# A change to a kernel

A Trainium2 kernel in raw Bass. Each change is traced through the code before it is run; then its result is given, and at the end why.

## The inputs

From the reference program:

~~~python
kernel_name = 'mk_pixart_seq_d2_seqx_r4_bc50b8'
~~~

The reference program's inputs, by name, type and shape:

~~~text
x: float32 [16, 128, 256]
cond_1024: float32 [16, 256]
ctx_1024: float32 [16, 128, 256]
L0_xcond_w_ada: float32 [256, 2304]
L0_xcond_b_ada: float32 [2304]
L0_xcond_w_qkv: float32 [256, 768]
L0_xcond_b_qkv: float32 [768]
L0_xcond_w_so: float32 [256, 256]
L0_xcond_b_so: float32 [256]
L0_xcond_w_q: float32 [256, 256]
L0_xcond_b_q: float32 [256]
L0_xcond_w_kv: float32 [256, 512]
L0_xcond_b_kv: float32 [512]
L0_xcond_w_co: float32 [256, 256]
L0_xcond_b_co: float32 [256]
L0_xcond_w_m1: float32 [256, 2048]
L0_xcond_b_m1: float32 [2048]
L0_xcond_w_m2: float32 [1024, 256]
L0_xcond_b_m2: float32 [256]
L1_xcond_Wq: float32 [256, 256]
L1_xcond_bq: float32 [256]
L1_xcond_Wkv: float32 [256, 512]
L1_xcond_bkv: float32 [512]
L1_xcond_Wp: float32 [256, 256]
L1_xcond_bp: float32 [256]
L1_xcond_Wss_q: float32 [256, 512]
L1_xcond_bss_q: float32 [512]
L1_xcond_Wss_kv: float32 [256, 512]
L1_xcond_bss_kv: float32 [512]
~~~

## The kernel

This version passes the check below. Parts that the changes do not touch are left out, as marked.

~~~python
from contextlib import ExitStack
import concourse.bass as bass
from concourse import mybir
F32 = mybir.dt.float32
ALU = mybir.AluOpType
ACT = mybir.ActivationFunctionType
AX = mybir.AxisListType
P = 128
B = 16
C = 256
CK = C // P
H = 16
D = C // H
HC = P // D
HID = 1024
HB = HID // P
SLOTS = 4
ITERS = B // SLOTS
QH = 4
PHASES = 3 * SLOTS
UNITS = PHASES * (H // QH)
RING = 6
FILLS = PHASES // RING
GONE = -(2.0 ** 127)
SELF, CROSS, LAST, MLP, CTX = range(5)
LNS = {SELF: 1e-6, CROSS: 1e-6, MLP: 1e-6, LAST: 1e-5, CTX: 1e-5}
NMOD = 4 * len(LNS)
NBIAS = 18 + 4 + 4 + 4 + 2 + 2 + 2 + 2 + 16
SCORE_AHEAD, TURN_LAG, SUM_LAG, O_LAG = 1, 3, 4, 5
SCORE_BANKS, TURN_BANKS, DENSE_BANKS = 3, 2, 2
EARLY, ON_TIME, LATE = range(3)
def dve_order(part):
    if part[0] in ("norm", "glu"):
        return EARLY
    return LATE if part[0] == "kv" or part[0] == "q" and part[1] != LAST else ON_TIME
PLAN, AHEAD = {}, {}
def _put(step, *part):
    if step < 0:
        AHEAD.setdefault(step + UNITS, []).append(part)
    else:
        PLAN.setdefault(step, []).append(part)
# ... lines 42 to 56 left out
STEPS = range(-SCORE_AHEAD, max(max(PLAN), UNITS + O_LAG - 1) + 1)
DENSE_USES = {"q": 1, "kv": 1, "turn": 1, "turn_ctx": 1, "out": 1, "up": 2}
NTH, COUNT = {}, {}
# ... lines 60 to 70 left out
DENSE, DENSE_FIRST, N_DENSE, N_FIRST = {}, {}, 0, 0
# ... lines 72 to 85 left out
GATE = {SELF: 0, CROSS: 1, MLP: 2}
N_OUT = COUNT["out"]
WEIGHTS = {("out", SELF): ("so",), ("kv", CROSS): ("kv",), ("q", CROSS): ("q",), ("out", CROSS): ("co",),
           ("up", 0): ("m1",), ("out", MLP): ("m2",), ("kv", LAST): ("lkv",), ("q", LAST): ("lq",),
           ("out", LAST): ("lp",)}
SCALED = {("q", CROSS): 2, ("q", LAST): 3}
KV_ORDER = [part[1:] for part in sorted((q for q in NTH if q[0] == "kv"), key=NTH.get)]
QUERY_BIAS = {SELF: 26, CROSS: 30, LAST: 34}
KEY_BIAS = {SELF: 28, CROSS: 32, LAST: 36}
def block_kernel(nc, a, out):
    with ExitStack() as ctx:
        def sb(name, *shape):
            return ctx.enter_context(nc.sbuf_tensor(name, list(shape), F32))
        def bank(name):
            return ctx.enter_context(nc.psum_tensor(name, [P, 512], F32))
        def sem(name):
            return ctx.enter_context(nc.semaphore(name))
# ... lines 103 to 111 left out
        l_p = sb("l_p", P, CK, C)
        w_query = {SELF: w_qkv[:, :, 0:C], CROSS: w_q[:], LAST: l_q[:]}
        w_key = {SELF: w_qkv[:, :, C:2 * C], CROSS: w_kv[:, :, 0:C], LAST: l_kv[:, :, 0:C]}
        w_value = {SELF: w_qkv[:, :, 2 * C:3 * C], CROSS: w_kv[:, :, C:2 * C], LAST: l_kv[:, :, C:2 * C]}
        w_out = {SELF: w_so, CROSS: w_co, LAST: l_p}
        b_value = sb("b_value", P, 3, C)
        b_out = sb("b_out", P, 4, C)
# ... lines 119 to 128 left out
        ctx_in = sb("ctx_in", P, SLOTS, C)
        gates = sb("gates", P, SLOTS, 3 * C)
        x_mid = sb("x_mid", P, SLOTS, C)
        x_skip = sb("x_skip", P, SLOTS, C)
        gated = sb("gated", P, C)
        x_norm = sb("x_norm", P, 3, C)
        ln_stats = sb("ln_stats", P, 4, 6)
        ln_mv = sb("ln_mv", P, 4, 2)
        ln_var = sb("ln_var", P, 4, 1)
        ln_rstd = sb("ln_rstd", P, 4, 1)
        h_t = sb("h_t", P, SLOTS, CK, P)
        ctx_t = sb("ctx_t", P, 1, CK, P)
        ctx_norm_t = sb("ctx_norm_t", P, 3, CK, P)
        q_t = sb("q_t", P, RING, CK, P)
        k_t = sb("k_t", P, 3, CK, P)
        k_blocks = sb("k_blocks", P, RING, CK, HC, P)
        v_pad = sb("v_pad", P, RING, H // 2, 2, 32)
        neg_max = sb("neg_max", P, 4, QH)
        probs = sb("probs", P, 4, QH, P)
        left = sb("left", P, 4, QH, P)
        top8 = sb("top8", P, 2, QH, 8)
        probs_t = sb("probs_t", P, 3, QH, P)
        inv_sum = sb("inv_sum", P, CK, P)
        o_t = sb("o_t", P, CK, P)
        lin_a = sb("lin_a", P, 2, 4, P)
        tanh_a = sb("tanh_a", P, 2, 4, P)
        half_b = sb("half_b", P, 2, 4, P)
        glu = sb("glu", P, HB, P)
        gate_rows = glu[0:B].rearrange("p j t -> p (j t)")[:, 0:3 * C]
        gates_dram = nc.dram_tensor("gates_dram", (B, 3 * C), F32).ap()
        FIRST = 2
        arena = k_blocks[:, FIRST:].rearrange("p r c h t -> p (r c h t)")
        NADA = 9 * C
        w_ada = arena[:, 0:CK * NADA].rearrange("p (c n) -> p c n", c=CK)
        ss_q = arena[:, CK * NADA:CK * (NADA + 2 * C)].rearrange("p (c n) -> p c n", c=CK)
        ss_kv = arena[:, CK * (NADA + 2 * C):CK * (NADA + 4 * C)].rearrange("p (c n) -> p c n", c=CK)
        spare = arena[0:B, CK * (NADA + 4 * C):]
# ... lines 166 to 169 left out
        o_bank = bank("o_bank")
        dense_bank = [bank(f"dense_bank{n}") for n in range(DENSE_BANKS)]
        o_view = o_bank[:].rearrange("p (c k t) -> p c k t", c=CK, k=2)
        cond_loaded = sem("cond_loaded")
        ada_loaded = [sem(f"ada_loaded{k}") for k in range(3)]
# ... lines 175 to 207 left out
        v_ready = sem("v_ready")
        skip_part = sem("skip_part")
        skip_ready = sem("skip_ready")
        gated_done = sem("gated_done")
        x_done = sem("x_done")
        lin_a_done = sem("lin_a_done")
        tanh_done = sem("tanh_done")
        half_b_done = sem("half_b_done")
        silu_done = sem("silu_done")
        glu_done = sem("glu_done")
        dense_ready = sem("dense_ready")
        dense_free = [sem(f"dense_free{n}") for n in range(DENSE_BANKS)]
        scores_ready = sem("scores_ready")
        topk_step = sem("topk_step")
        scored = sem("scored")
        left_ready = sem("left_ready")
        probs_ready = sem("probs_ready")
        mask_done = sem("mask_done")
        top_ready = sem("top_ready")
        turned = sem("turned")
        probs_t_ready = sem("probs_t_ready")
        o_ready = sem("o_ready")
        inv_done = sem("inv_done")
        o_t_ready = sem("o_t_ready")
        block = ctx.enter_context(nc.Block())
        def phase_of(kind, s):
            return SLOTS * kind + s
        @block.sync
        def _(sp):
            def chunks(w):
                return w.rearrange("(c p) n -> p c n", p=P)
            def rows(v):
                return v.rearrange("(c p) -> c p", p=P)
            sp.dma_start(cond, a["cond_1024"]).then_inc(cond_loaded, 16)
            at = 0
            for v in (a["L0_xcond_b_ada"], a["L1_xcond_bss_q"], a["L1_xcond_bss_kv"],
                      a["L0_xcond_b_qkv"][0:2 * C], a["L0_xcond_b_q"], a["L0_xcond_b_kv"][0:C],
# ... lines 245 to 263 left out
            def place_k(part, i):
                r = phase_of(*part[1:]) % RING
                sp.wait_ge(k_ready, i * COUNT["kv"] + NTH[part] + 1)
                for h in range(HC):
                    rows_h = slice(D * h, D * h + D)
                    sp.dma_start(k_blocks[rows_h, r, :, h, :], k_t[rows_h, NTH[part] % 3]).then_inc(k_placed[r], 16)
            for s in range(FIRST, SLOTS):
                sp.dma_start(x_in[:, s, :], a["x"][s]).then_inc(x_loaded[s], 16)
            for s in range(SLOTS):
                sp.dma_start(ctx_in[:, s, :], a["ctx_1024"][s]).then_inc(ctx_loaded[s], 16)
            for key, dst, src in (("kv", w_kv, "L0_xcond_w_kv"), ("so", w_so, "L0_xcond_w_so"),
                                  ("q", w_q, "L0_xcond_w_q"), ("lq", l_q, "L1_xcond_Wq")):
                sp.dma_start(dst[:], chunks(a[src])).then_inc(w_loaded[key], 16)
            sp.wait_ge(blocks_zeroed, 1)
            for t in sorted(AHEAD):
# ... lines 279 to 281 left out
            for n, v in enumerate((a["L0_xcond_b_so"], a["L0_xcond_b_co"], a["L1_xcond_bp"],
                                   a["L0_xcond_b_m2"])):
                sp.dma_start(b_out[:, n, :], v.partition_broadcast(P)).then_inc(b_out_loaded, 16)
            for key, dst, src in (("lkv", l_kv, "L1_xcond_Wkv"),
                                  ("m1", w_m1, "L0_xcond_w_m1"), ("co", w_co, "L0_xcond_w_co"),
                                  ("m2", w_m2, "L0_xcond_w_m2"), ("lp", l_p, "L1_xcond_Wp")):
                sp.dma_start(dst[:], chunks(a[src])).then_inc(w_loaded[key], 16)
            sp.wait_ge(setup_dve, 9)
            sp.dma_start(gates_dram, gate_rows).then_inc(gates_stored, 16)
# ... lines 291 to 295 left out
            def body(i, more):
                for t in STEPS:
                    for part in PLAN.get(t, ()):
                        name, kind, s = part
                        nxt = (i + 1) * SLOTS + s
                        if name == "kv":
                            place_k(part, i)
                            if kind == CROSS and more:
                                sp.dma_start(ctx_in[:, s, :], a["ctx_1024"][nxt]).then_inc(ctx_loaded[s], 16)
                        if name == "out":
                            if kind == LAST or more:
                                sp.wait_ge(x_done, i * N_OUT + NTH[part] + 1)
                                sp.sem_inc(sp_passed, 1)
                            if kind == LAST:
                                sp.dma_start(out[i * SLOTS + s], x_mid[:, s, :]).then_inc(y_stored, 16)
                            if kind == SELF and more:
                                sp.dma_start(x_in[:, s, :], a["x"][nxt]).then_inc(x_loaded[s], 16)
                            if kind == MLP and more:
                                sp.dma_start(gates[:, s, :], gates_dram[nxt].partition_broadcast(P)).then_inc(gates_loaded[s], 16)
                    for part in AHEAD.get(t, ()) if more else ():
                        if part[0] == "kv":
                            place_k(part, i + 1)
                sp.wait_ge(y_stored, (i + 1) * 16 * SLOTS)
                sp.sem_inc(y_gone, 1)
            with sp.Fori(0, ITERS - 1) as i:
                body(i, True)
            body(ITERS - 1, False)
        @block.gpsimd
        def _(pool):
            nc.gpsimd.memset(ident[:], 0.0).then_inc(ident_step, 1)
            pool.wait_ge(ident_step, 1)
            nc.gpsimd.affine_select(out=ident[:], in_=ident[:], compare_op=ALU.not_equal, fill=1.0,
                                    base=0, pattern=[[-1, P]], channel_multiplier=1).then_inc(consts_ready, 1)
            nc.gpsimd.memset(minus_half[:], -0.5)
            nc.gpsimd.memset(v_pad[:], 0.0)
            nc.gpsimd.memset(one_cols[:], 0.0).then_inc(ident_step, 1)
            pool.wait_ge(ident_step, 2)
            nc.gpsimd.memset(one_cols[:, 0, 0:D], 1.0)
            nc.gpsimd.memset(one_cols[:, 1, D:2 * D], 1.0).then_inc(consts_ready, 1)
            nc.gpsimd.memset(k_blocks[:, 0:FIRST], 0.0).then_inc(blocks_zeroed, 1)
            def scale_query(kind):
                key, w = {SELF: "qkv", CROSS: "q", LAST: "lq"}[kind], w_query[kind]
                pool.wait_ge(w_loaded[key], 16)
                nc.gpsimd.tensor_scalar(w, w, 0.25, 1.0, ALU.mult, ALU.mult).then_inc(w_scaled, 1)
            pool.wait_ge(consts_ready, 2)
            scale_query(SELF)
            def dense_part(part, i, base, round_, n_dense):
                name, kind, s = part
                n = NTH[part]
                if name == "stats":
                    pool.wait_ge(stats_done, i * COUNT["stats"] + n + 1)
                    pool.sem_inc(pool_passed, 1)
                    nc.gpsimd.tensor_scalar(ln_var[:, n % 4], ln_mv[:, n % 4, 1:2], LNS[kind], 1.0,
                                            ALU.add, ALU.mult).then_inc(var_done, 1)
                    pool.wait_ge(var_done, i * COUNT["stats"] + n + 1)
                    nc.gpsimd.tensor_tensor(ln_rstd[:, n % 4], ln_var[:, n % 4], minus_half[:],
                                            ALU.pow).then_inc(rstd_done, 1)
                if name == "skip":
                    x_old = x_in if kind == SELF else x_mid
                    if kind == SELF:
                        pool.wait_ge(x_loaded[s], (i + 1) * 16)
                        pool.wait_ge(gates_loaded[s], (i + 1) * 16)
                    else:
                        before = {CROSS: SELF, MLP: CROSS, LAST: MLP}[kind]
                        pool.wait_ge(x_done, i * N_OUT + NTH["out", before, s] + 1)
                    bias = b_out[:, {SELF: 0, CROSS: 1, LAST: 2, MLP: 3}[kind], :]
                    if s == 0:
                        pool.wait_ge(b_out_loaded, 4 * 16)
                    if kind in GATE:
                        g = gates[:, s, GATE[kind] * C:(GATE[kind] + 1) * C]
                        nc.gpsimd.tensor_tensor(x_skip[:, s, :], bias, g, ALU.mult).then_inc(skip_part, 1)
                        m = n - sum(1 for q in PLAN_SKIPS_LAST if q < n)
                        pool.wait_ge(skip_part, i * (COUNT["skip"] - SLOTS) + m + 1)
                        bias = x_skip[:, s, :]
                    nc.gpsimd.tensor_tensor(x_skip[:, s, :], x_old[:, s, :], bias,
                                            ALU.add).then_inc(skip_ready, 1)
                if name == "glu":
                    pool.wait_ge(silu_done, i * COUNT["glu"] + n + 1)
                    pool.wait_ge(half_b_done, i * COUNT["glu"] + n + 1)
                    nc.gpsimd.tensor_tensor(glu[:, 4 * kind:4 * kind + 4], tanh_a[:, n % 2],
                                            half_b[:, n % 2], ALU.mult).then_inc(glu_done, 1)
            def dense_parts(i, t, more, early):
                for part in PLAN.get(t, ()):
                    if (part[0] in ("stats", "glu")) == early:
                        dense_part(part, i, i * N_DENSE, i * (N_DENSE // DENSE_BANKS),
                                   (DENSE if more else DENSE_LAST)[part])
                for part in AHEAD.get(t, ()) if more else ():
                    if (part[0] in ("stats", "glu")) == early:
                        dense_part(part, i + 1, i * N_DENSE, i * (N_DENSE // DENSE_BANKS), DENSE[part])
            def body(i, more):
                for t in STEPS:
                    dense_parts(i, t, more, True)
                    if 0 <= t < UNITS and SLOTS * 4 <= t < 2 * SLOTS * 4:
                        n = t - SLOTS * 4
                        pool.wait_ge(left_ready, i * 4 * SLOTS + n + 1)
                        pool.sem_inc(pool_passed, 1)
                        nc.gpsimd.tensor_scalar(left[:, t % 4], left[:, t % 4], GONE, None,
                                                ALU.is_equal).then_inc(mask_done, 1)
                        pool.wait_ge(mask_done, i * 4 * SLOTS + n + 1)
                        pool.wait_ge(probs_ready, i * UNITS + t + 1)
                        nc.gpsimd.tensor_tensor(left[:, t % 4], left[:, t % 4], probs[:, t % 4],
                                                ALU.mult).then_inc(top_ready, 1)
                    dense_parts(i, t, more, False)
            for t in sorted(AHEAD):
                for part in AHEAD[t]:
                    dense_part(part, 0, 0, 0, DENSE_FIRST[part])
            scale_query(CROSS)
            pool.wait_ge(setup_dve, 9)
            nc.gpsimd.memset(k_blocks[:, FIRST:FIRST + 2], 0.0).then_inc(blocks_zeroed, 1)
            scale_query(LAST)
            with pool.Fori(0, ITERS - 1) as i:
                body(i, True)
            body(ITERS - 1, False)
        @block.scalar
        def _(act):
            act.wait_ge(cond_loaded, 16)
            nc.scalar.activation(cond_tanh, cond, ACT.Tanh, scale=0.5).then_inc(setup_act, 1)
            def dense_part(part, i, base, round_, n_dense):
                name, kind, s = part
                n = n_dense
                if name in ("turn", "turn_ctx"):
# ... lines 417 to 421 left out
                    d = dense_bank[n % DENSE_BANKS]
                    dst, at = (h_t[:, s], 0) if name == "turn" else (ctx_norm_t[:, s % 3], 2 * P)
                    if name == "turn_ctx":
                        nc.scalar.copy(ctx_t[:, 0].rearrange("p c t -> p (c t)"), d[:, 0:2 * P])
                    ln = {SELF: 0, CROSS: 1, MLP: 2, LAST: 3, CTX: 4}[kind]
                    for c in range(CK):
                        e = nc.scalar.activation(dst[:, c], d[:, at + P * c:at + P * c + P], ACT.Identity,
                                                 scale=mod_now[:, s, 4 * ln + c:4 * ln + c + 1],
                                                 bias=mod_now[:, s, 4 * ln + 2 + c:4 * ln + 3 + c])
                        if c == 0:
                            e.then_inc(h_ready, 1)
# ... lines 433 to 435 left out
                if name == "up":
# ... lines 437 to 441 left out
                    for j in range(4):
                        col = 46 + 4 * kind + j
                        e = nc.scalar.activation(half_b[:, m % 2, j], dense_bank[(n + 1) % DENSE_BANKS][:, P * j:P * j + P],
                                                 ACT.Identity, scale=0.5, bias=bias_cols[:, col:col + 1])
                    e.then_inc(half_b_done, 1)
                    act.wait_ge(half_b_done, i * COUNT["up"] + m + 1)
                    act.sem_inc(dense_free[(n + 1) % DENSE_BANKS], 1)
            def dense_parts(i, t, more):
                for part in PLAN.get(t, ()):
                    dense_part(part, i, i * N_DENSE, i * (N_DENSE // DENSE_BANKS),
                               (DENSE if more else DENSE_LAST)[part])
                for part in AHEAD.get(t, ()) if more else ():
                    dense_part(part, i + 1, i * N_DENSE, i * (N_DENSE // DENSE_BANKS), DENSE[part])
            def body(i, more):
                for t in STEPS:
                    u = t - TURN_LAG
                    if 0 <= u < UNITS:
                        act.wait_ge(turned, i * UNITS + u + 1)
                        nc.scalar.copy(probs_t[:, u % 3].rearrange("p h t -> p (h t)"),
                                       turn_bank[u % TURN_BANKS][:]).then_inc(probs_t_ready, 1)
                    if 0 <= t < UNITS:
                        act.wait_ge(scored, i * UNITS + t + 1)
                        for h in range(QH):
                            e = nc.scalar.activation(probs[:, t % 4, h], score_bank[t % SCORE_BANKS][:, P * h:P * h + P],
                                                     ACT.Exp, bias=neg_max[:, t % 4, h:h + 1])
                        e.then_inc(probs_ready, 1)
                    dense_parts(i, t, more)
            for t in sorted(AHEAD):
                for part in AHEAD[t]:
                    dense_part(part, 0, 0, 0, DENSE_FIRST[part])
            act.wait_ge(consts_ready, 2)
            act.wait_ge(setup_dve, 9)
            zero = one_cols[:, 0, D:D + 1]
            for r in range(FIRST + 2, RING):
                nc.scalar.copy(k_blocks[:, r].rearrange("p c h t -> p (c h t)"),
                               zero.broadcast_to([P, CK * HC * P])).then_inc(blocks_zeroed, 1)
            with act.Fori(0, ITERS - 1) as i:
                body(i, True)
            body(ITERS - 1, False)
        @block.vector
        def _(dve):
            dve.wait_ge(setup_act, 1)
            nc.vector.scalar_tensor_tensor(out=cond_silu, in0=cond_tanh, scalar=1.0, in1=cond,
                                           op0=ALU.add, op1=ALU.mult).then_inc(setup_dve, 1)
            dve.wait_ge(setup_dve, 1)
            nc.vector.tensor_scalar(cond_silu, cond_silu, 0.5, None, ALU.mult).then_inc(setup_dve, 1)
            dve.wait_ge(setup_pe, 1)
            nc.vector.tensor_copy(bias_cols[:], dense_bank[0][:, 0:NBIAS]).then_inc(setup_dve, 1)
# ... lines 490 to 497 left out
            nc.vector.tensor_copy(to_ss[:, :, 2:4], ss[:, :, 2:4])
            for kind in (SELF, CROSS, LAST):
                q = bias_cols[:, QUERY_BIAS[kind]:QUERY_BIAS[kind] + CK]
                nc.vector.tensor_scalar(q, q, 0.25, None, ALU.mult)
            nc.vector.tensor_scalar(bias_cols[:, 46:46 + HB], bias_cols[:, 46:46 + HB], 0.5, None,
                                    ALU.mult).then_inc(setup_dve, 1)
            dve.wait_ge(setup_pe, 2)
            nc.vector.tensor_copy(silu_t[:].rearrange("p c b -> p (c b)"),
# ... lines 506 to 509 left out
            mod_psum = score_bank[0][:, 0:NMOD * B].rearrange("p (j b) -> p j b", b=B)
            nc.vector.tensor_tensor(to_mod[:, 0:4], mod_psum[:, 0:4], mod_bias[:, 0:4].unsqueeze(2).broadcast_to([P, 4, B]),
                                    ALU.add).then_inc(setup_dve, 1)
            dve.wait_ge(setup_dve, 6)
# ... lines 514 to 516 left out
            def top_k(i, u):
                n = u - 4 * SLOTS
                bank_u, l = score_bank[u % SCORE_BANKS], left[:, u % 4]
                base = (i * 4 * SLOTS + n) * 4
                for h in range(QH):
                    e = nc.vector.max(top8[:, 0, h], bank_u[:, P * h:P * h + P])
                e.then_inc(topk_step, 1)
                dve.wait_ge(topk_step, base + 1)
                nc.vector.tensor_scalar(neg_max[:, u % 4].unsqueeze(2), top8[:, 0, :, 0:1], -1.0, None,
                                        ALU.mult)
                for h in range(QH):
                    e = nc.vector.match_replace(l[:, h], top8[:, 0, h], bank_u[:, P * h:P * h + P], GONE)
                e.then_inc(topk_step, 1)
                dve.wait_ge(topk_step, base + 2)
                dve.sem_inc(scored, 1)
                for h in range(QH):
                    e = nc.vector.max(top8[:, 1, h], l[:, h])
                e.then_inc(topk_step, 1)
# ... lines 535 to 541 left out
            def dense_part(part, i, base, round_, n_dense):
# ... lines 543 to 545 left out
                if name == "stats":
# ... lines 547 to 553 left out
                    else:
                        before = {CROSS: SELF, MLP: CROSS, LAST: MLP}[kind]
                        dve.wait_ge(x_done, i * N_OUT + NTH["out", before, s] + 1)
                    nc.vector.bn_stats(ln_stats[:, m % 4], src).then_inc(bn_done, 1)
                    dve.wait_ge(bn_done, i * COUNT["stats"] + m + 1)
                    dve.sem_inc(dve_passed, 1)
                    nc.vector.bn_aggr(ln_mv[:, m % 4], ln_stats[:, m % 4]).then_inc(stats_done, 1)
                if name == "norm":
# ... lines 562 to 564 left out
                    nc.vector.tensor_scalar(x_norm[:, m % 3], src, ln_mv[:, g, 0:1], ln_rstd[:, g, 0:1],
                                            ALU.subtract, ALU.mult).then_inc(norm_done, 1)
                if name == "q":
                    r = phase_of(kind, s) % RING
                    b = bias_cols[:, QUERY_BIAS[kind]:QUERY_BIAS[kind] + CK]
                    dve.wait_ge(dense_ready, base + n + 1)
                    nc.vector.tensor_tensor(q_t[:, r], d[:, 0:C].rearrange("p (c t) -> p c t", t=P),
                                            b.unsqueeze(2).broadcast_to([P, CK, P]), ALU.add).then_inc(q_ready, 1)
                    dve.wait_ge(q_ready, i * COUNT["q"] + m + 1)
                    dve.sem_inc(dense_free[n % DENSE_BANKS], 1)
                if name == "kv":
# ... lines 576 to 581 left out
                    nc.vector.tensor_tensor(k_t[:, m % 3], d[:, 0:C].rearrange("p (c t) -> p c t", t=P),
                                            b.unsqueeze(2).broadcast_to([P, CK, P]), ALU.add).then_inc(k_ready, 1)
                    v = v_pad[:, r].rearrange("p g a j -> p (g a j)").rearrange("p (g w) -> p g w", w=64)
                    for odd in range(2):
                        src = d[:, C:2 * C].rearrange("p (g a j) -> p g a j", a=2, j=D)[:, :, odd]
                        bv = b_value[:, kind].rearrange("p (g a j) -> p g a j", a=2, j=D)[:, :, odd]
                        e = nc.vector.tensor_tensor(v[:, :, 48 * odd:48 * odd + D], src, bv, ALU.add)
                    e.then_inc(v_ready, 1)
                    dve.wait_ge(v_ready, i * COUNT["kv"] + m + 1)
                    dve.sem_inc(dense_free[n % DENSE_BANKS], 1)
                if name == "out":
                    dve.wait_ge(dense_ready, base + n + 1)
                    skip = i * COUNT["skip"] + NTH["skip", kind, s] + 1
                    if kind == LAST:
# ... lines 596 to 599 left out
                        dve.sem_inc(dense_free[n % DENSE_BANKS], 1)
                    else:
                        g = gates[:, s, GATE[kind] * C:(GATE[kind] + 1) * C]
                        dve.wait_ge(gates_loaded[s], (i + 1) * 16)
                        nc.vector.tensor_tensor(gated[:], d[:, 0:C], g, ALU.mult).then_inc(dense_free[n % DENSE_BANKS], 1)
                        dve.wait_ge(dense_free[n % DENSE_BANKS], round_ + n // DENSE_BANKS + 2)
                        dve.wait_ge(skip_ready, skip)
# ... lines 607 to 610 left out
                if name == "up":
                    dve.wait_ge(dense_ready, base + n + 1)
                    b = bias_cols[:, 38 + 4 * kind:42 + 4 * kind]
                    nc.vector.tensor_tensor(lin_a[:, m % 2], d[:].rearrange("p (j t) -> p j t", t=P),
                                            b.unsqueeze(2).broadcast_to([P, 4, P]), ALU.add).then_inc(lin_a_done, 1)
                    dve.wait_ge(lin_a_done, i * COUNT["up"] + m + 1)
                    dve.sem_inc(dense_free[n % DENSE_BANKS], 1)
                if name == "glu":
                    dve.wait_ge(tanh_done, i * COUNT["glu"] + m + 1)
                    nc.vector.scalar_tensor_tensor(
                        out=tanh_a[:, m % 2].rearrange("p j t -> p (j t)"),
                        in0=tanh_a[:, m % 2].rearrange("p j t -> p (j t)"), scalar=1.0,
                        in1=lin_a[:, m % 2].rearrange("p j t -> p (j t)"),
                        op0=ALU.add, op1=ALU.mult).then_inc(silu_done, 1)
            def dense_parts(i, t, more, when):
                for part in PLAN.get(t, ()):
                    if dve_order(part) == when:
                        dense_part(part, i, i * N_DENSE, i * (N_DENSE // DENSE_BANKS),
                                   (DENSE if more else DENSE_LAST)[part])
                for part in AHEAD.get(t, ()) if more else ():
                    if dve_order(part) == when:
                        dense_part(part, i + 1, i * N_DENSE, i * (N_DENSE // DENSE_BANKS), DENSE[part])
            def body(i, more):
                for t in STEPS:
                    dense_parts(i, t, more, EARLY)
                    u = t - O_LAG
                    if 0 <= u < UNITS and u % 4 == 3:
                        ph = u // 4
                        dve.wait_ge(o_ready, i * PHASES + ph + 1)
                        nc.vector.reciprocal(inv_sum[:], o_view[:, :, 1]).then_inc(inv_done, 1)
                        dve.wait_ge(inv_done, i * PHASES + ph + 1)
                        nc.vector.tensor_tensor(o_t[:], o_view[:, :, 0], inv_sum[:], ALU.mult).then_inc(o_t_ready, 1)
                    if 0 <= t < UNITS:
                        dve.wait_ge(scores_ready, i * UNITS + t + 1)
                        dve.sem_inc(dve_passed, 1)
                        if t // (4 * SLOTS) == CROSS:
                            top_k(i, t)
                        else:
                            nc.vector.tensor_reduce(neg_max[:, t % 4], score_bank[t % SCORE_BANKS][:].rearrange("p (h t) -> p h t", t=P),
                                                    AX.X, ALU.max, negate=True).then_inc(scored, 1)
                    dense_parts(i, t - 1, more, LATE)
                    dense_parts(i, t, more, ON_TIME)
            for t in sorted(AHEAD):
                for part in AHEAD[t]:
                    dense_part(part, 0, 0, 0, DENSE_FIRST[part])
            dve.wait_ge(setup_pe, 4)
            nc.vector.tensor_tensor(to_mod[:, 4:], mod_psum[:, 4:], mod_bias[:, 4:].unsqueeze(2).broadcast_to([P, NMOD - 4, B]),
                                    ALU.add).then_inc(setup_dve, 1)
            dve.wait_ge(gate_bias_loaded, 16)
            dve.wait_ge(setup_pe, 5)
            nc.vector.tensor_tensor(gate_rows[:, 0:2 * C], score_bank[1][0:B, :], gate_bias[:, 0:2 * C],
                                    ALU.add).then_inc(setup_dve, 1)
            nc.vector.tensor_tensor(gate_rows[:, 2 * C:3 * C], score_bank[2][0:B, 0:C], gate_bias[:, 2 * C:3 * C],
                                    ALU.add).then_inc(setup_dve, 1)
            dve.wait_ge(setup_dve, 9)
            with dve.Fori(0, ITERS - 1) as i:
                body(i, True)
            body(ITERS - 1, False)
        @block.tensor
        def _(pe):
            pe.wait_ge(consts_ready, 1)
            pe.wait_ge(rows_loaded, 9 * 16)
            nc.tensor.transpose(dense_bank[0][:, 0:NBIAS], bias_rows[:], ident[0:NBIAS, 0:NBIAS]).then_inc(setup_pe, 1)
            pe.wait_ge(setup_dve, 2)
            for c in range(CK):
                e = nc.tensor.transpose(dense_bank[1][:, B * c:B * c + B], cond_silu[:, P * c:P * c + P], ident[0:B, 0:B])
            e.then_inc(setup_pe, 1)
            pe.wait_ge(setup_dve, 5)
            def modulate(first, w):
                for j, block_w in enumerate(w, first):
                    for c in range(CK):
                        e = nc.tensor.matmul(score_bank[0][:, B * j:B * j + B], block_w[:, c], silu_t[:, c],
                                             start=(c == 0), stop=(c == CK - 1))
                return e
            def ada_blocks(k):
                return [w_ada[:, :, C * m + P * c:C * m + P * c + P] for m in (3 * k + 1, 3 * k) for c in range(CK)]
# ... lines 687 to 690 left out
            def dense_part(part, i, base, round_, n_dense):
# ... lines 692 to 701 left out
                if name == "turn":
                    pe.wait_ge(norm_done, i * COUNT["norm"] + NTH["norm", kind, s] + 1)
                    g = NTH["norm", kind, s] % 3
                    for c in range(CK):
                        e = nc.tensor.transpose(d[:, P * c:P * c + P], x_norm[:, g, P * c:P * c + P], ident[:])
                    e.then_inc(dense_ready, 1)
                if name == "turn_ctx":
                    pe.wait_ge(norm_done, i * COUNT["norm"] + NTH["norm", kind, s] + 1)
                    g = NTH["norm", kind, s] % 3
                    for c in range(CK):
                        nc.tensor.transpose(d[:, P * c:P * c + P], ctx_in[:, s, P * c:P * c + P], ident[:])
                    for c in range(CK):
                        e = nc.tensor.transpose(d[:, P * (2 + c):P * (3 + c)], x_norm[:, g, P * c:P * c + P], ident[:])
                    e.then_inc(dense_ready, 1)
                if name == "q":
                    pe.wait_ge(h_ready, (i * COUNT["turn"] + NTH["turn", kind, s] + 1) * 2)
                    for j in range(CK):
                        for c in range(CK):
                            e = nc.tensor.matmul(d[:, P * j:P * j + P], w_query[kind][:, c, P * j:P * j + P],
                                                 h_t[:, s, c], start=(c == 0), stop=(c == CK - 1))
                    e.then_inc(dense_ready, 1)
                if name == "kv":
                    src = {SELF: h_t[:, s], CROSS: ctx_t[:, 0], LAST: ctx_norm_t[:, s % 3]}[kind]
                    turn = ("turn", SELF, s) if kind == SELF else ("turn_ctx", CTX, s)
                    pe.wait_ge(h_ready, (i * COUNT["turn"] + NTH[turn] + 1) * 2)
                    for j in range(CK):
                        for c in range(CK):
                            nc.tensor.matmul(d[:, P * j:P * j + P], w_key[kind][:, c, P * j:P * j + P],
                                             src[:, c], start=(c == 0), stop=(c == CK - 1))
                    for c in range(CK):
                        e = nc.tensor.matmul(d[:, C:2 * C], src[:, c], w_value[kind][:, c],
                                             start=(c == 0), stop=(c == CK - 1))
                    e.then_inc(dense_ready, 1)
                if name == "out" and kind != MLP:
                    pe.wait_ge(o_t_ready, i * PHASES + phase_of(kind, s) + 1)
                    for c in range(CK):
                        e = nc.tensor.matmul(d[:, 0:C], o_t[:, c], w_out[kind][:, c],
                                             start=(c == 0), stop=(c == CK - 1))
                    e.then_inc(dense_ready, 1)
                if name == "up":
                    if kind == 0:
                        pe.wait_ge(h_ready, (i * COUNT["turn"] + NTH["turn", MLP, s] + 1) * 2)
                    for lin in range(2):
# ... lines 745 to 747 left out
                        for j in range(4):
                            at = HID * lin + P * (4 * kind + j)
                            for c in range(CK):
                                e = nc.tensor.matmul(d[:, P * j:P * j + P], w_m1[:, c, at:at + P], h_t[:, s, c],
                                                     start=(c == 0), stop=(c == CK - 1))
                        e.then_inc(dense_ready, 1)
                if name == "out" and kind == MLP:
                    for j in range(HB):
                        if j % 4 == 0:
                            pe.wait_ge(glu_done, i * COUNT["glu"] + NTH["glu", j // 4, s] + 1)
                        e = nc.tensor.matmul(d[:, 0:C], glu[:, j], w_m2[:, j],
                                             start=(j == 0), stop=(j == HB - 1))
                    e.then_inc(dense_ready, 1)
            def dense_parts(i, t, more):
                for part in PLAN.get(t, ()):
                    dense_part(part, i, i * N_DENSE, i * (N_DENSE // DENSE_BANKS),
                               (DENSE if more else DENSE_LAST)[part])
                for part in AHEAD.get(t, ()) if more else ():
                    dense_part(part, i + 1, i * N_DENSE, i * (N_DENSE // DENSE_BANKS), DENSE[part])
            def body(i, more):
                for t in STEPS:
                    u = t - TURN_LAG
                    if 0 <= u < UNITS:
                        if u // (4 * SLOTS) == CROSS:
                            pe.wait_ge(top_ready, i * 4 * SLOTS + u - 4 * SLOTS + 1)
                            src = left
                        else:
                            pe.wait_ge(probs_ready, i * UNITS + u + 1)
                            src = probs
                        if u >= TURN_BANKS:
                            pe.wait_ge(probs_t_ready, i * UNITS + u - TURN_BANKS + 1)
                        for h in range(QH):
                            e = nc.tensor.transpose(turn_bank[u % TURN_BANKS][:, P * h:P * h + P], src[:, u % 4, h], ident[:])
                        e.then_inc(turned, 1)
                    u = t + SCORE_AHEAD
                    if 0 <= u < UNITS:
                        ph, c, blk = u // 4, u % 4 // 2, 4 * (u % 2)
                        kind, s, r = ph // SLOTS, ph % SLOTS, ph % RING
                        if u % 4 == 0:
                            pe.wait_ge(q_ready, i * COUNT["q"] + NTH["q", kind, s] + 1)
                            pe.wait_ge(k_placed[r], i * FILLS * 16 * HC + 16 * HC * (ph // RING + 1))
                        if u >= SCORE_BANKS:
                            pe.wait_ge(probs_ready, i * UNITS + u - SCORE_BANKS + 1)
                        nc.tensor.matmul(score_bank[u % SCORE_BANKS][:], q_t[:, r, c],
                                         k_blocks[:, r, c, blk:blk + 4].rearrange("p h t -> p (h t)"),
                                         start=True, stop=True).then_inc(scores_ready, 1)
                    u = t - SUM_LAG
                    if 0 <= u < UNITS:
                        ph, c = u // 4, u % 4 // 2
                        kind, s, r = ph // SLOTS, ph % SLOTS, ph % RING
                        if u % 4 == 0:
                            pe.wait_ge(v_ready, i * COUNT["kv"] + NTH["kv", kind, s] + 1)
                            if ph:
                                pe.wait_ge(o_t_ready, i * PHASES + ph)
                        pe.wait_ge(probs_t_ready, i * UNITS + u + 1)
                        for what in range(2):
                            for g in range(2):
                                lane = 32 * (2 * (u % 2) + g)
                                for odd in range(2):
                                    w = v_pad[:, r, 2 * (u % 4) + g, odd] if what == 0 else one_cols[:, odd]
                                    e = nc.tensor.matmul(o_view[lane:lane + 32, c, what], w, probs_t[:, u % 3, 2 * g + odd],
                                                         start=(odd == 0), stop=(odd == 1))
                        if u % 4 == 3:
                            e.then_inc(o_ready, 1)
                    dense_parts(i, t, more)
            for t in sorted(AHEAD):
                for part in AHEAD[t]:
                    if part == ("turn", SELF, 1):
                        for k in range(1, 3):
                            pe.wait_ge(ada_loaded[k], 16)
                            modulate(4 * k, ada_blocks(k))
                    dense_part(part, 0, 0, 0, DENSE_FIRST[part])
            pe.wait_ge(ss_loaded, 2 * 16)
            modulate(12, [w[:, :, P * c:P * c + P] for w in (ss_q, ss_kv) for c in range(4)]).then_inc(setup_pe, 1)
            for k in range(3):
                dst = score_bank[1][0:B, C * k:C * k + C] if k < 2 else score_bank[2][0:B, 0:C]
                for c in range(CK):
                    e = nc.tensor.matmul(dst, silu_t[:, c], w_ada[:, c, C * (3 * k + 2):C * (3 * k + 3)],
                                         start=(c == 0), stop=(c == CK - 1))
            e.then_inc(setup_pe, 1)
# ... lines 828 to 832 left out
PLAN_SKIPS_LAST = [NTH["skip", LAST, s] for s in range(SLOTS)]
_INS = ["x", "cond_1024", "ctx_1024", "L0_xcond_w_ada", "L0_xcond_b_ada", "L0_xcond_w_qkv", "L0_xcond_b_qkv",
# ... lines 835 to 838 left out
def kernel(**inputs):
# ... lines 840 to 845 left out
    for name in _INS:
        arr = np.ascontiguousarray(inputs[name])
        arrays[f"in_{name}"] = arr
        aps[name] = nc.dram_tensor(f"in_{name}", arr.shape, _mybir.dt.from_np(arr.dtype), kind="ExternalInput").ap()
    out = nc.dram_tensor("out_y", (B, P, C), F32, kind="ExternalOutput").ap()
# ... lines 851 to 854 left out
~~~

## The check

Each version is built for the chip and then run in the instruction-level simulator with its race detector on. The run must end, and the outputs must be finite and agree with the reference within bounds. A version can fail by a data race, a semaphore race, a deadlock, NaN or inf, wrong values, a read of memory that it has not written, or a refusal by the build. The simulator fills memory that was never written with NaN and refuses most reads of bytes that still belong to an earlier tile. The race detector takes semaphore waits and drains, with what follows from them, as order. Queue order serves between TensorE's matmuls and transposes, except in the row-tile case below; on another engine it does not order a compute instruction's write after an earlier compute instruction's read, whatever the distance. It also counts as data races, when nothing orders them, two engines on one PSUM bank and 32-partition quadrant, reads included; two matmuls from different row tiles of one tiling mode into one bank and quadrant; and two Pool instructions in which different Q7 cores both read or both write the same 16 partitions, the cores being counted from each operand's start partition. A wait on an engine's compute instruction covers its earlier compute instructions. Most reads of SBUF or PSUM bytes last written under another tensor's name are refused, padding included.

## Change 1, to the kernel above

~~~diff
--- before.py
+++ after.py
@@ -144,6 +144,7 @@
         k_blocks = sb("k_blocks", P, RING, CK, HC, P)
         v_pad = sb("v_pad", P, RING, H // 2, 2, 32)
         neg_max = sb("neg_max", P, 4, QH)
+        row_sum = sb("row_sum", P, 4, QH)
         probs = sb("probs", P, 4, QH, P)
         left = sb("left", P, 4, QH, P)
         top8 = sb("top8", P, 2, QH, 8)
@@ -223,7 +224,8 @@
         left_ready = sem("left_ready")
         probs_ready = sem("probs_ready")
         mask_done = sem("mask_done")
-        top_ready = sem("top_ready")
+        inv_row_done = sem("inv_row_done")
+        weights_ready = sem("weights_ready")
         turned = sem("turned")
         probs_t_ready = sem("probs_t_ready")
         o_ready = sem("o_ready")
@@ -385,6 +387,13 @@
             def body(i, more):
                 for t in STEPS:
                     dense_parts(i, t, more, True)
+                    u = t - 1
+                    if 0 <= u < UNITS and u // (4 * SLOTS) != CROSS:
+                        n = u if u < 4 * SLOTS else u - 4 * SLOTS
+                        pool.wait_ge(inv_row_done, i * (UNITS - 4 * SLOTS) + n + 1)
+                        nc.gpsimd.tensor_tensor(probs[:, u % 4], probs[:, u % 4],
+                                                row_sum[:, u % 4].unsqueeze(2).broadcast_to([P, QH, P]),
+                                                ALU.mult).then_inc(weights_ready, 1)
                     if 0 <= t < UNITS and SLOTS * 4 <= t < 2 * SLOTS * 4:
                         n = t - SLOTS * 4
                         pool.wait_ge(left_ready, i * 4 * SLOTS + n + 1)
@@ -394,7 +403,7 @@
                         pool.wait_ge(mask_done, i * 4 * SLOTS + n + 1)
                         pool.wait_ge(probs_ready, i * UNITS + t + 1)
                         nc.gpsimd.tensor_tensor(left[:, t % 4], left[:, t % 4], probs[:, t % 4],
-                                                ALU.mult).then_inc(top_ready, 1)
+                                                ALU.mult).then_inc(weights_ready, 1)
                     dense_parts(i, t, more, False)
             for t in sorted(AHEAD):
                 for part in AHEAD[t]:
@@ -463,7 +472,8 @@
                         act.wait_ge(scored, i * UNITS + t + 1)
                         for h in range(QH):
                             e = nc.scalar.activation(probs[:, t % 4, h], score_bank[t % SCORE_BANKS][:, P * h:P * h + P],
-                                                     ACT.Exp, bias=neg_max[:, t % 4, h:h + 1])
+                                                     ACT.Exp, bias=neg_max[:, t % 4, h:h + 1],
+                                                     accum_out=row_sum[:, t % 4, h:h + 1])
                         e.then_inc(probs_ready, 1)
                     dense_parts(i, t, more)
             for t in sorted(AHEAD):
@@ -637,9 +647,12 @@
                     if 0 <= u < UNITS and u % 4 == 3:
                         ph = u // 4
                         dve.wait_ge(o_ready, i * PHASES + ph + 1)
-                        nc.vector.reciprocal(inv_sum[:], o_view[:, :, 1]).then_inc(inv_done, 1)
-                        dve.wait_ge(inv_done, i * PHASES + ph + 1)
-                        nc.vector.tensor_tensor(o_t[:], o_view[:, :, 0], inv_sum[:], ALU.mult).then_inc(o_t_ready, 1)
+                        if ph // SLOTS == CROSS:
+                            nc.vector.reciprocal(inv_sum[:], o_view[:, :, 1]).then_inc(inv_done, 1)
+                            dve.wait_ge(inv_done, i * SLOTS + ph % SLOTS + 1)
+                            nc.vector.tensor_tensor(o_t[:], o_view[:, :, 0], inv_sum[:], ALU.mult).then_inc(o_t_ready, 1)
+                        else:
+                            nc.vector.tensor_copy(o_t[:], o_view[:, :, ph % 2]).then_inc(o_t_ready, 1)
                     if 0 <= t < UNITS:
                         dve.wait_ge(scores_ready, i * UNITS + t + 1)
                         dve.sem_inc(dve_passed, 1)
@@ -648,6 +661,10 @@
                         else:
                             nc.vector.tensor_reduce(neg_max[:, t % 4], score_bank[t % SCORE_BANKS][:].rearrange("p (h t) -> p h t", t=P),
                                                     AX.X, ALU.max, negate=True).then_inc(scored, 1)
+                    u = t - 1
+                    if 0 <= u < UNITS and u // (4 * SLOTS) != CROSS:
+                        dve.wait_ge(probs_ready, i * UNITS + u + 1)
+                        nc.vector.reciprocal(row_sum[:, u % 4], row_sum[:, u % 4]).then_inc(inv_row_done, 1)
                     dense_parts(i, t - 1, more, LATE)
                     dense_parts(i, t, more, ON_TIME)
             for t in sorted(AHEAD):
@@ -768,12 +785,8 @@
                 for t in STEPS:
                     u = t - TURN_LAG
                     if 0 <= u < UNITS:
-                        if u // (4 * SLOTS) == CROSS:
-                            pe.wait_ge(top_ready, i * 4 * SLOTS + u - 4 * SLOTS + 1)
-                            src = left
-                        else:
-                            pe.wait_ge(probs_ready, i * UNITS + u + 1)
-                            src = probs
+                        pe.wait_ge(weights_ready, i * UNITS + u + 1)
+                        src = left if u // (4 * SLOTS) == CROSS else probs
                         if u >= TURN_BANKS:
                             pe.wait_ge(probs_t_ready, i * UNITS + u - TURN_BANKS + 1)
                         for h in range(QH):
@@ -797,15 +810,17 @@
                         kind, s, r = ph // SLOTS, ph % SLOTS, ph % RING
                         if u % 4 == 0:
                             pe.wait_ge(v_ready, i * COUNT["kv"] + NTH["kv", kind, s] + 1)
-                            if ph:
-                                pe.wait_ge(o_t_ready, i * PHASES + ph)
+                            turns = kind != CROSS and (ph - 1) // SLOTS != CROSS
+                            if ph > turns:
+                                pe.wait_ge(o_t_ready, i * PHASES + ph - turns)
                         pe.wait_ge(probs_t_ready, i * UNITS + u + 1)
-                        for what in range(2):
+                        for what in range(2 if kind == CROSS else 1):
                             for g in range(2):
                                 lane = 32 * (2 * (u % 2) + g)
                                 for odd in range(2):
                                     w = v_pad[:, r, 2 * (u % 4) + g, odd] if what == 0 else one_cols[:, odd]
-                                    e = nc.tensor.matmul(o_view[lane:lane + 32, c, what], w, probs_t[:, u % 3, 2 * g + odd],
+                                    place = what if kind == CROSS else ph % 2
+                                    e = nc.tensor.matmul(o_view[lane:lane + 32, c, place], w, probs_t[:, u % 3, 2 * g + odd],
                                                          start=(odd == 0), stop=(odd == 1))
                         if u % 4 == 3:
                             e.then_inc(o_ready, 1)
~~~

### Trace

1. The hunks, in order.
 - `row_sum` is a new SBUF tensor `[P, 4, QH]`, 64 bytes per partition.
 - `top_ready` becomes `inv_row_done` and `weights_ready`.
 - Pool multiplies `probs[:, u % 4]` by `row_sum` at u = t - 1 for the SELF and LAST units. The CROSS mask product now increments `weights_ready`.
 - ScalarE's Exp gains `accum_out=row_sum[...]`.
 - VectorE, at the end of a phase, keeps reciprocal and multiply for CROSS only. Otherwise it copies `o_view[:, :, ph % 2]` to `o_t`, and `inv_done` counts change.
 - VectorE inverts `row_sum` in place at u = t - 1.
 - PE's transposes wait on `weights_ready`.
 - PE's output matmuls relax the `o_t_ready` wait through `turns`, drop the sum matmuls outside CROSS, and write `place = ph % 2`.

2. Who writes `row_sum` before its first read? Exp at step t writes the four columns of slot t % 4, and the last Exp increments `probs_ready`. VectorE executes `dve.wait_ge(probs_ready, i * UNITS + u + 1)` before `reciprocal(row_sum[:, u % 4], ...)`. A wait on an engine's compute instruction covers its earlier compute instructions, so all four columns are in. Pool then waits `inv_row_done`. Each hand-off has its own wait.

3. Counts of `inv_row_done`: u = 0 gives n = 0 and wait 1; u = 15 gives 16; u = 32 gives n = 16 and wait 17; u = 47 gives 32. UNITS - 16 = 32 per trip, so trip i = 1 starts at 33. The numbers agree.

4. Does `weights_ready` rise in unit order? At t = 16 Pool first handles u = 15 and then the CROSS unit 16. At t = 32, u = 31 is CROSS and is skipped, and t = 32 is past the mask branch. At t = 33 unit 32 follows. Each unit adds one, 48 per trip, which matches `i * UNITS + u + 1`.

5. Reuse of slots: can Exp for unit 4 overwrite `probs` or `row_sum` slot 0 while Pool or VectorE still reads unit 0? ScalarE at step 3 waits `turned` for u = 0. That transpose waited on `weights_ready` 1, which follows Pool's product and VectorE's reciprocal. Step 4's Exp comes later on that queue and inherits the wait. The CROSS sums that nobody inverts lie under the same `turned` chain.

6. Can the new chain block itself? PE's transpose of unit u is at PE step u + 3; Pool and VectorE supply it at step u + 1. VectorE's step u + 1 needs `scores_ready` of unit u + 1, which PE issues at step u. `probs_ready` of u needs only `scored` of u from VectorE's step u. No cycle shows in the printed lines. The bodies of several dense parts and the PLAN lines are left out.

7. Operands: Pool's new product has all operands in SBUF. The copy into `o_t` has one PSUM input and an SBUF output. The accumulator output is something ScalarE's ACTIVATE can give. `inv_done` waits are `i * SLOTS + ph % SLOTS + 1`, so 1 to 4 for ph 4 to 7, with four increments per trip. These hold.

8. Values: after Pool's product the weights are normalised, so the copy needs no division. CROSS keeps its sum in place 1 and its product in place 0. The selection `src = left if ... CROSS else probs` is as before. The arithmetic stands.

9. Now the relaxed wait:
 `turns = kind != CROSS and (ph - 1) // SLOTS != CROSS`
 `if ph > turns: pe.wait_ge(o_t_ready, i * PHASES + ph - turns)`.
 By hand: ph = 1 gives turns = True, 1 > 1 is false, and there is no wait. ph = 2 waits for 1, that is phase 0. ph = 4 has turns False and waits 4; ph = 8 has turns False and waits 8; ph = 9 waits 8, which is phase 7; ph = 11 waits 10, which is phase 9. So for ph = 1, 2, 3, 9, 10 and 11, phase ph may write while phase ph - 1 is still being copied out.

10. Does alternating the place make that safe? The bytes are disjoint: `o_view` is `"p (c k t) -> p c k t"` with c = 2, k = 2, t = 128, so place 0 holds columns 0-127 and 256-383, and place 1 holds 128-255 and 384-511. But `o_bank` is one `[P, 512]` F32 tensor, 2048 bytes per partition. The Trainium skill's PSUM page puts a bank at exactly 2 KiB and says that two engines on one bank and quadrant collide even at disjoint columns. Both places share that bank.

11. Quadrants: phase 1 begins with u = 4, u % 2 = 0, lanes 0 and 32, writing quadrants 0 and 1; u = 5 writes lanes 64 and 96. `tensor_copy(o_t[:], o_view[:, :, 0])` reads all 128 partitions of the bank. So the pair meets in both bank and quadrant.

12. Does another wait order unit 4's matmuls after the copy of phase 0? They run at PE step 7 and need `probs_t_ready` 5, hence `turned` 5, `weights_ready` 5 and `inv_row_done` 5. VectorE issues `inv_row_done` 5 at its step t = 5. The copy of phase 0 is at u = t - 5 = 3, so t = 8, three steps later. Unit 5 depends on VectorE's step 6 and unit 6 on step 7, still before the copy. Only unit 7's reciprocal, at step 8, follows the copy on VectorE's queue.

13. In the other direction, the copy waits `o_ready` 1, attached to the last matmul of unit 3 at PE step 6. That covers phase 0's matmuls and nothing of units 4 to 6. PE's other waits at step 7 are `probs_t_ready` for the transpose bank, `probs_ready` for scores and `v_ready`; all concern VectorE work earlier than its step 8. The `out` part waits `o_t_ready`, but its planned step is in the left-out lines. It would have to sit between the sums of units 3 and 4 on PE, in step 6, to close this, and nothing printed puts it there.

14. The removed wait, `if ph: pe.wait_ge(o_t_ready, i * PHASES + ph)`, was the line that kept PE's writes off the bank during VectorE's reads. The same opening returns for ph = 2, 3, 9, 10 and 11. CROSS phases and phase 8 keep the full wait.

15. Weighing: counts, values, slots and operands come out consistent, and no deadlock is visible. The fault met first is at ph = 1 of the first trip: TensorE writes quadrants 0 and 1 of `o_bank` with no order against VectorE's copy of phase 0 from that bank. The expected report is a PSUM bank conflict, counted as a data race. The remaining doubt is the unseen step of the `out` part.

Verdict before the run: it fails with a data race (chance of passing: 6 in 100).

### Result

The version failed with a data race.

~~~text
PsumBankConflict: PSUM bank conflict (core 0): PE WRITE(o_bank) and the earlier DVE READ(o_bank) both use PSUM bank 5, partitions 0-31, and nothing orders them: the earlier instruction is DVE instruction #64 and engine PE is only synchronized with DVE instructions through #62.
Prior Instruction I-3005 : DVE TensorCopy wait:S[o_ready]>=R[DVE_tmp_3002] out=[dt.float32@o_t_set:[[256, 128], [1, 256]]] in=[dt.float32@o_bank_set:[[512, 128], [256, 2], [1, 128]]]  update:S[o_t_ready]++1
Current Instruction I-5696 :  PE Matmult wait:S[probs_t_ready]>=R[PE_tmp_5622] out=[dt.float32@o_bank_set+128:[[512, 32], [1, 128]]] in=[dt.float32@probs_t_set+512:[[1536, 128], [1, 128]], dt.float32@v_pad_set+512:[[3072, 128], [1, 32]]] start_tensor_calc=True stop_tensor_calc=False tile_size=(128, 32) tile_position=(0, 0) 
~~~

## Trying a fix

Step 9, with steps 10 and 11, found this: the `Matmult` at `o_bank_set+128` is unit 4's first, in place 1; DVE #64 is phase 0's `TensorCopy`, and PE is synchronized only through #62. Every phase needs the preceding `o_t_ready`; all eight banks are taken.

~~~diff
--- before.py
+++ after.py
@@ -811,7 +811,6 @@
                         if u % 4 == 0:
                             pe.wait_ge(v_ready, i * COUNT["kv"] + NTH["kv", kind, s] + 1)
-                            turns = kind != CROSS and (ph - 1) // SLOTS != CROSS
-                            if ph > turns:
-                                pe.wait_ge(o_t_ready, i * PHASES + ph - turns)
+                            if ph:
+                                pe.wait_ge(o_t_ready, i * PHASES + ph)
                         pe.wait_ge(probs_t_ready, i * UNITS + u + 1)
                         for what in range(2 if kind == CROSS else 1):
~~~

The full wait orders every phase's first output matmul after the copy or multiply of the phase before, so alternating places no longer overlap in time. With SUM_LAG 4 and O_LAG 5, both sides meet at step 8 for phase 1, and VectorE copies before its score work, so no cycle appears. The normalisation on Pool stays. Hidden risks are the accumulator output and an order that the dropped `inv_done` waits used to give left-out parts; both look small. Chance of passing: 83 in 100.

The patched version passed the check.

The run confirms that the restored wait cures the fault and that no second one stood behind it in the check; the patched version was not run on a chip. It gives up the overlap of adjacent phases; `place = ph % 2` stays without a use. The restored wait asks for the preceding `o_t_ready` in phases 1 to 11 only: `if ph:` exempts phase 0. "All eight banks are taken" rests partly on left-out declarations.

## Why change 1 failed

The deciding rule comes from the check and the Trainium skill's PSUM page: two engines must not access one bank and quadrant together, whatever the columns. Before the change, `if ph:` with `pe.wait_ge(o_t_ready, i * PHASES + ph)` kept TensorE off `o_bank` until VectorE had finished reading the phase before.

A chip would be exposed too: the PSUM page measures a TensorE write against a VectorE read at disjoint columns as a `PSUM_COLLISION`, with wrong data read. It needs the two to overlap in time.

The trace in hindsight. Steps 9 to 11 decided it, with step 12's conclusion that nothing else orders unit 4.

Steps 12 and 13 are false in their step numbers: `SUM_LAG` is 4, so the sums of unit 3 run at PE step 7 and those of unit 4 at step 8, and the `out` part would have had to sit in step 7. Step 12 is also wrong about unit 6: its sums, at PE step 10, follow the transposes of unit 7, whose wait on `weights_ready` 8 comes after the copy on VectorE's queue. Unit 4 stays unordered: by its sums PE's wait on `weights_ready` has reached only 6, from VectorE's step 6, and the message has PE synchronized with DVE instructions only through #62, before the copy, #64.

Steps 6 and 13 rested on left-out lines: the dense schedule and the planned step of `out`. Step 14's list of further openings, at ph = 2, 3, 9, 10 and 11, rests on the planned steps of `out` as well, and the run reports only the one at ph = 1. The failing run settles step 13's point, since no wait there ordered the pair, and the patched version settles step 6's, for deadlock. The patched version also settles the doubts about the accumulator output, the counts, the slots and the values, as it keeps those lines.

The message's operands fix the writing phase as 1: `v_pad_set+512` is ring slot 1, so ph is 1 or 7, and phase 7 is CROSS, which puts its `v_pad` product in place 0.

To carry over. When a change replaces a wait on a PSUM reader by alternating halves of a tensor, work out the halves' bytes against the 2 KiB bank and the quadrants: disjoint columns of one bank and quadrant do not separate TensorE's writes from VectorE's reads.
